# A change to a kernel

A Trainium2 kernel in raw Bass. Each change is traced through the code before it is run; then its result is given, and at the end why.

## The inputs

From the reference program:

~~~python
kernel_name = 'mk_vit_tower_cls_d2_tok_img1024_r4_274b4b'
~~~

The reference program's inputs, by name, type and shape:

~~~text
x: float32 [64, 3, 64, 64]
cls_tok: float32 [1, 1, 256]
L0_tok_W: float32 [768, 256]
L0_attn_Wr: float32 [256, 256]
L0_attn_Wk: float32 [256, 256]
L0_attn_Wv: float32 [256, 256]
L0_attn_Wo: float32 [256, 256]
L0_attn_r_mu: float32 [256]
L0_attn_k_mu: float32 [256]
L0_attn_v_mu: float32 [256]
L0_attn_w: float32 [256]
L0_attn_u: float32 [256]
L0_ffn_gate_w: float32 [1024, 256]
L0_ffn_up_w: float32 [1024, 256]
L0_ffn_down_w: float32 [256, 1024]
L0_ffn_s_in: float32 [1]
L0_ffn_s_in_down: float32 [1]
L1_attn_Wq: float32 [256, 1024]
L1_attn_Wk: float32 [256, 1024]
L1_attn_Wv: float32 [256, 1024]
L1_attn_Wo: float32 [1024, 256]
L1_attn_bo: float32 [256]
L1_ffn_gate_w: float32 [64, 256]
L1_ffn_gate_b: float32 [64]
L1_ffn_w1: float32 [64, 176, 256]
L1_ffn_w2: float32 [64, 256, 176]
L1_ffn_w3: float32 [64, 176, 256]
L1_ffn_ws1: float32 [352, 256]
L1_ffn_ws2: float32 [256, 352]
L1_ffn_ws3: float32 [352, 256]
~~~

## The kernel

This version passes the check below. Parts that the changes do not touch are left out, as marked.

~~~python
from contextlib import ExitStack
import concourse.bass as bass
from concourse import mybir
F32 = mybir.dt.float32
BF16 = mybir.dt.bfloat16
F32R = mybir.dt.float32r
I32 = mybir.dt.int32
U32 = mybir.dt.uint32
ALU = mybir.AluOpType
ACT = mybir.ActivationFunctionType
AX = mybir.AxisListType
RMAX = bass.bass_isa.ReduceOp.max
P = 128
B, T, D = 64, 17, 256
N = B * T
NT = -(-N // P)
DC = D // P
CH = 4
CW = N // CH
CB = B // CH
PF = 768 // P
I0 = 1024
IC = I0 // P
BLK = 16
NBW = 2048 // BLK
NHB = I0 // BLK
E_MAGIC = 2.0 ** 20
Q_MAGIC = 2.0 ** 22
Q_FLOOR = Q_MAGIC * (1.0 + 2.0 ** -7)
# ... lines 30 to 33 left out
GT = 16
GW = 4 * T
SLOT = 32
# ... lines 37 to 42 left out
def rows(t):
    return min(P, N - t * P)
def bc(ap, axis, n):
    a = ap.unsqueeze(axis)
    shape = list(a.shape)
    shape[axis] = n
    return a.broadcast_to(shape)
# ... lines 50 to 69 left out
    def cut(self, shape, dt=F32):
        n = 1
        for x in shape[1:]:
            n *= x
        words = n if dt != BF16 else -(-n // 2)
        a = self.tile[0:shape[0], self.at:self.at + words]
        self.at += words
        assert self.at <= self.words, (self.at, self.words)
        if dt != F32:
            a = a.bitcast(dt)[:, 0:n]
        if len(shape) == 3:
            a = a.rearrange("p (a b) -> p a b", a=shape[1])
        if len(shape) == 4:
            a = a.rearrange("p (a b c) -> p a b c", a=shape[1], b=shape[2])
        return a
def build(nc, A, out):
    with ExitStack() as ctx:
# ... lines 87 to 92 left out
        ps = ctx.enter_context(nc.psum_tensor("ps", [P, 8, 512], F32))
# ... lines 94 to 97 left out
        ident_bf = sb("ident_bf", [P, P], BF16)
        stats = sb("stats", [P, NT, 6])
        mv = sb("mv", [P, NT, 2])
# ... lines 101 to 105 left out
        wT = [sb("wgT", [P, DC, I0], BF16), sb("wuT", [P, DC, I0], BF16), sb("wdT", [P, IC, D], BF16)]
        gsc = sb("gsc", [P, 5])
        gs6 = sb("gs6", [P, 5])
        gin = sb("gin", [P, 5])
        gil = sb("gil", [P, 5])
        alp = sb("alp", [P, 3])
# ... lines 112 to 115 left out
        before = sb("before", [P, P], BF16)
# ... lines 117 to 121 left out
        reg1 = Region(early.enter_context(nc.sbuf_tensor("region1", [P, R1W], F32)), R1W)
# ... lines 123 to 127 left out
        wraw = [reg1.cut([P, 2048]) for _ in range(3)]
# ... lines 129 to 131 left out
        wsc = reg1.cut([P, 3, NBW])
        wscm = reg1.cut([P, NBW], BF16)
        wscb = reg1.cut([P, NBW], BF16)
        R2W = 28000
        reg2 = Region(early.enter_context(nc.sbuf_tensor("region2", [P, R2W], F32)), R2W)
# ... lines 137 to 146 left out
        mix = [reg2.cut([P, DC, N]) for _ in range(3)]
# ... lines 148 to 154 left out
        sA = [reg2.cut([P, N]) for _ in range(2)]
        sB = [reg2.cut([P, N]) for _ in range(2)]
        reg2.restart()
        xsc = reg2.cut([P, 3, 3 * D])
        xam = reg2.cut([P, NT, D // BLK])
        xss = reg2.cut([P, 3, NT, D // BLK])
        xsm = reg2.cut([P, NT, D // BLK], BF16)
        xsb = reg2.cut([P, NT, D // BLK], BF16)
# ... lines 163 to 176 stand in the diff
        vT = reg2.cut([P, B, SLOT])
        vp = [reg2.cut([P, GT, P]) for _ in range(2)]
        sc = reg2.cut([P, 2 * GT, SLOT])
        prT = reg2.cut([P, 2 * GT, SLOT])
        pbd = [reg2.cut([P, 2 * GT, GW]) for _ in range(2)]
        attnT = reg2.cut([P, HP, N])
# ... lines 183 to 187 left out
        wpair = [reg1.cut([P, 3, DC, P]) for _ in range(2)]
# ... lines 189 to 191 left out
        shared_w = [reg1.cut([P, DC, SI]) for _ in range(2)]
# ... lines 193 to 198 left out
        w13 = [reg1.cut([P, DC, 2 * EI]) for _ in range(4)]
        w2 = [reg1.cut([EH, 2, D]) for _ in range(4)]
# ... lines 201 to 218 left out
        shg = [reg2.cut([P, CW]) for _ in range(3)]
        shu = [reg2.cut([P, CW]) for _ in range(3)]
        onehot = [reg2.cut([P, CAP, NT], BF16) for _ in range(2)]
        cols = [reg2.cut([P, NT, 5], BF16) for _ in range(2)]
        slw = [reg2.cut([P, 1]) for _ in range(4)]
        slf = [reg2.cut([P, 1]) for _ in range(4)]
        sld = [reg2.cut([P, 1]).bitcast(U32) for _ in range(4)]
        sli = [reg2.cut([P, 1]).bitcast(U32) for _ in range(4)]
        xb = [reg2.cut([P, D]) for _ in range(4)]
        es = [reg2.cut([P, EI]) for _ in range(2)]
# ... lines 229 to 281 left out
        ln_tr, ln_nT = ({k: sem(f"{x}{k}") for k in (0, 2, 3)} for x in ("ln_tr", "ln_nT"))
# ... lines 283 to 294 left out
        s_wdiv = sem("s_wdiv")
# ... lines 296 to 298 left out
        s_hdiv = sem("s_hdiv")
        s_habs = sem("s_habs")
# ... lines 301 to 306 left out
        s_wq = sem("s_wq")
        s_alp = sem("s_alp")
        s_wtr = sem("s_wtr")
        s_wT = sem("s_wT")
# ... lines 311 to 313 left out
        s_gu = sem("s_gu")
        s_gate = sem("s_gate")
        s_hid = sem("s_hid")
        s_hq = sem("s_hq")
        s_htr = sem("s_htr")
        s_hqT = sem("s_hqT")
        s_down = sem("s_down")
        s_h2 = sem("s_h2")
# ... lines 322 to 394 left out
        LN_PARTS = [(0, 6), (6, NT)]
        RKV = [(1, 0), (2, 0), (1, 1), (2, 1), (0, 0), (0, 1)]
        MIXED = {1: 2, 2: 4, 0: 6}
        wqb = [wq4, wq4b, wq4]
        groups = [(0, 2), (2, 4), (4, 6), (6, 8), (8, 9)]
        @block.sync
        def _(sp):
# ... lines 402 to 423 left out
            sp.wait_ge(s_wT, 6)
# ... lines 425 to 443 left out
            for t in range(NT):
                sp.wait_ge(ln_xn[3], t + 1)
                sp.dma_start(x_rows[t * P:t * P + rows(t), :], xn[0:rows(t), t, :]).then_inc(s_xrow, 16)
# ... lines 447 to 477 left out
        def _(pool):
# ... lines 479 to 481 left out
            nc.gpsimd.memset(mv[:, :, :], 1.0).then_inc(s_const, 1)
# ... lines 483 to 487 left out
            nc.gpsimd.tensor_copy(ident_bf[:, :], ident[:, :]).then_inc(s_ident, 1)
# ... lines 489 to 493 left out
            def ln(k, part):
                a, b = LN_PARTS[part]
                pool.wait_ge(ln_pow, 2 * k + part + 1)
# ... lines 497 to 517 left out
            pool.wait_ge(s_down, NT)
# ... lines 519 to 521 left out
            nc.gpsimd.memset(sc[:, :, T:SLOT], 0.0).then_inc(s_zero, 1)
# ... lines 523 to 526 left out
            nc.gpsimd.tensor_tensor(h[:, :, :], h[:, :, :], bc(bo, 1, NT), ALU.add).then_inc(s_hbo, 1)
# ... lines 528 to 559 left out
            def add(e, m):
# ... lines 561 to 566 left out
                nc.gpsimd.indirect_dma_start(
                    out=y_rows[m % 2], out_offset=bass.IndirectOffsetOnAxis(ap=sld[m], axis=0), in_=yb[m], in_offset=None,
                    bounds_check=last_row, oob_is_err=False, compute_op=ALU.add).then_inc(s_add[m % 2], 16)
            def pool_step(n, m):
                if not isinstance(n, int) or 0 <= n + 3 < E:
                    gather(n + 3, (m + 3) % 4)
                if not isinstance(n, int) or 0 <= n - 2 < E:
                    add(n - 2, (m - 2) % 4)
# ... lines 575 to 577 left out
        def _(pe):
            def ln(k, lo=0, hi=len(groups)):
                pe.wait_ge(s_ident, 2)
                for g in range(lo, hi):
                    a, b = groups[g]
                    pe.wait_ge(ln_xn[k], b)
                    if g >= 2:
                        pe.wait_ge(ln_nT[k] if k < 2 else ln_low[k], g - 1)
                    for t in range(a, b):
                        for c in range(DC):
                            last = nc.tensor.transpose(
                                ps[:, g % 2, c * 256 + (t - a) * P:c * 256 + (t - a) * P + rows(t)],
                                xn[0:rows(t), t, c * P:(c + 1) * P], ident[0:rows(t), 0:rows(t)])
# ... lines 591 to 598 left out
            for t in range(NT):
                if t % 3 == 0:
                    pe.wait_ge(s_patch[t // 3], 16)
                if t >= 8:
                    pe.wait_ge(s_h0, t - 7)
                for c in range(PF):
                    nc.tensor.matmul(ps[0:rows(t), t % 8, 0:D], patch[:, c, t * P:t * P + rows(t)], tokw[:, c, :],
                                     start=(c == 0), stop=False)
                nc.tensor.matmul(ps[0:rows(t), t % 8, 0:D], clsm[:, t * P:t * P + rows(t)], clsr,
# ... lines 608 to 613 stand in the diff
                if o == 0:
                    pe.wait_ge(s_mix, MIXED[s])
                for q in range(CH):
                    b = 2 + n % 6
                    if n >= 6:
                        pe.wait_ge(s_rkv_ev, n - 5)
                    for c in range(DC):
                        mm = nc.tensor.matmul(ps[:, b, 0:CW], rw[:, s, c * D + o * P:c * D + (o + 1) * P],
# ... lines 622 to 640 stand in the diff
                if t < 6:
                    pe.wait_ge(s_rkv_ev, 24)
                else:
                    pe.wait_ge(s_h1, t - 5)
                for c in range(DC):
                    mm = nc.tensor.matmul(ps[0:rows(t), 2 + t % 6, 0:D], vv[:, c, t * P:t * P + rows(t)],
                                          rw[:, 3, c * D:(c + 1) * D], start=(c == 0), stop=(c == DC - 1))
                mm.then_inc(s_wo0, 1)
            def transpose_tokens(g):
                pe.wait_ge(s_xq, g + 1)
                pe.wait_ge(s_wT, 6 if g == 2 else 4)
                bank = ps[:, min(g, 1), :].bitcast(BF16)
                for c in range(DC):
                    for t in range(3 * g, 3 * g + 3):
                        at = c * 3 * P + (t - 3 * g) * P
                        mm = nc.tensor.transpose(bank[:, at:at + rows(t)], xq[0:rows(t), t, c * P:(c + 1) * P],
                                                 ident_bf[0:rows(t), 0:rows(t)])
                mm.then_inc(s_xtr, 1)
            transpose_tokens(0)
            for n in range(NT + 3):
                if n < NT:
# ... lines 662 to 665 left out
                    for m in range(2):
                        if t >= 1:
                            pe.wait_ge((s_gate, s_hid)[m], t)
                        for j in range(2):
                            for c in range(DC):
                                mm = nc.tensor.matmul(ps[0:rows(t), 2 + 2 * m + j, :], xqT[:, c, t * P:t * P + rows(t)],
                                                      wT[m][:, c, j * 512:(j + 1) * 512], start=(c == 0), stop=(c == 1))
                        mm.then_inc(s_gu, 1)
# ... lines 674 to 678 left out
                if n >= 3:
                    t = n - 3
                    pe.wait_ge(s_hq, t + 1)
                    if t >= 1:
                        pe.wait_ge(s_hqT, t)
                    if t == 0:
                        pe.wait_ge(s_wT, 6)
                    bank = ps[:, 6, :].bitcast(BF16)
                    for j in range(IC):
                        mm = nc.tensor.transpose(bank[:, j * P:j * P + rows(t)], hq[t % 4][0:rows(t), j * P:(j + 1) * P],
                                                 ident_bf[0:rows(t), 0:rows(t)])
                    mm.then_inc(s_htr, 1)
                    pe.wait_ge(s_hqT, t + 1)
                    if t >= 2:
                        pe.wait_ge(s_h2, t - 1)
# ... lines 694 to 697 left out
                    mm.then_inc(s_down, 1)
            pe.wait_ge(s_h2, NT)
# ... lines 700 to 751 left out
            pe.wait_ge(ln_low[2], len(groups))
# ... lines 753 to 773 left out
            for q in range(CH):
# ... lines 775 to 779 left out
                if q == 2:
                    ln(3, 3)
                    pe.wait_ge(ln_low[3], len(groups))
# ... lines 783 to 865 left out
            for t in range(NT):
                pe.wait_ge(s_sh_ev, 24) if t < 4 else pe.wait_ge(s_h4, t - 3)
                for ic, (a, b) in enumerate(SIC):
                    mm = nc.tensor.matmul(ps[0:rows(t), t % 4, 0:D], hsh[0:b - a, ic, t * P:t * P + rows(t)],
# ... lines 870 to 874 left out
        def _(act):
            def norm(k, part):
                act.wait_ge(ln_scale, 2 * k + part + 1)
                for t in range(*LN_PARTS[part]):
                    r = slice(0, rows(t))
                    nc.scalar.activation(xn[r, t, :], h[r, t, :], ACT.Identity, scale=rstd[r, t:t + 1],
                                         bias=shift[r, t:t + 1]).then_inc(ln_xn[k], 1)
            def ln(k, lo=0, hi=len(groups)):
                for g in range(lo, hi):
                    a, b = groups[g]
                    act.wait_ge(ln_tr[k], g + 1)
                    w = (b - 1 - a) * P + rows(b - 1)
                    nc.scalar.activation((nT if k < 2 else nTh)[:, :, a * P:a * P + w],
                                         ps[:, g % 2, :].rearrange("p (c n) -> p c n", c=DC)[:, :, 0:w],
                                         ACT.Copy).then_inc(ln_nT[k], 1)
            def weight_size(m):
                act.wait_ge(s_wdiv, m + 1)
                if m == 2:
                    act.wait_ge(s_wtr, 2)
                nc.scalar.activation(wqb[m], wraw[m], ACT.Abs, scale=Q_MAGIC).then_inc(s_wabs, 1)
            for t in range(NT):
                act.wait_ge(s_tokmm, t + 1)
# ... lines 897 to 908 stand in the diff
            for s in (1, 2, 0):
                for c in range(DC):
                    nc.scalar.activation(mix[s][:, c, :].rearrange("p (b t) -> p b t", t=T)[:, :, 1:T],
                                         nT[:, c, :].rearrange("p (b t) -> p b t", t=T)[:, :, 0:T - 1],
                                         ACT.Copy, scale=omu[:, s, c:c + 1]).then_inc(s_shift, 1)
            act.wait_ge(s_rw, 16 * 5)
# ... lines 915 to 920 stand in the diff
                for j in range(2):
                    nc.scalar.activation(d0[:, 2 * o + j, :], msk.rearrange("p b t -> p (b t)"), ACT.Copy,
                                         scale=edec[:, j, o:o + 1]).then_inc(s_d0, 1)
            act.wait_ge(s_yzero, 16)
            act.wait_ge(s_scanz, 1)
            n = 0
            for s, o in RKV:
                for q in range(CH):
                    act.wait_ge(s_rkv, n + 1)
                    src = ps[:, 2 + n % 6, 0:CW]
                    cs = slice(q * CW, (q + 1) * CW)
                    if s == 0:
                        nc.scalar.activation(sig[:, o, cs], src, ACT.Sigmoid).then_inc(s_rkv_ev, 1)
                    elif s == 1:
                        nc.scalar.activation(ekk[:, o, cs], src, ACT.Exp)
                        nc.scalar.activation(
                            dB[:, o, cs].rearrange("p (b t) -> p b t", t=T)[:, :, 2:T],
                            src.rearrange("p (b t) -> p b t", t=T)[:, :, 1:T - 1],
                            ACT.Exp, scale=-1.0).then_inc(s_rkv_ev, 1)
# ... lines 940 to 957 stand in the diff
                act.wait_ge(s_xtr, g + 1)
                w = 2 * P + rows(3 * g + 2)
                nc.scalar.activation(xqT[:, :, g * 3 * P:g * 3 * P + w],
                                     ps[:, min(g, 1), :].bitcast(BF16)[:, 0:6 * P].rearrange(
                                         "p (c n) -> p c n", c=DC)[:, :, 0:w], ACT.Copy).then_inc(s_xqT, 1)
            def token_size(g):
                act.wait_ge(s_xdiv, g + 1)
                nc.scalar.activation(xq[:, 3 * g:3 * g + 3, :].rearrange("p t n -> p (t n)"), xsc[:, g, :], ACT.Abs,
                                     scale=Q_MAGIC).then_inc(s_xabs, 1)
            def hidden_size(t):
# ... lines 968 to 974 stand in the diff
            act.wait_ge(s_alp, 1)
            for n in range(NT + 3):
                if n < NT:
                    r = slice(0, rows(n))
                    act.wait_ge(s_gu, 2 * n + 1)
                    if n >= 2:
                        act.wait_ge(s_hid, n - 1)
                    nc.scalar.activation(gate[n % 2][r, :], ps[r, 2:4, :].rearrange("p a b -> p (a b)"),
                                         ACT.Silu, scale=alp[r, 0:1]).then_inc(s_gate, 1)
# ... lines 984 to 987 left out
                if n == 2:
                    move_weight(2)
                if n >= 3:
                    t = n - 3
                    act.wait_ge(s_htr, t + 1)
                    if t >= 2:
                        act.wait_ge(s_down, t - 1)
                    nc.scalar.activation(hqT[t % 2][:, :, 0:rows(t)],
                                         ps[:, 6, :].bitcast(BF16).rearrange("p (j n) -> p j n", j=IC)[:, :, 0:rows(t)],
                                         ACT.Copy).then_inc(s_hqT, 1)
            norm(2, 0)
            norm(2, 1)
            ln(2)
            def high_part(n, j):
                act.wait_ge(s_wpair[j], 16 * (n // 2 + 1) if isinstance(n, int) else (n - j) * 8 + 16)
                nc.scalar.activation(wpair_h[j], wpair[j], ACT.Copy).then_inc(s_whi, 1)
            def move(n, j):
                first = 0 if isinstance(n, int) and n == 0 else 4 * HPF * n - 8
                if not (isinstance(n, int) and n == HP):
                    for k in range(12):
                        act.wait_ge(s_fill, first + k + 1)
                        q = k % 4
                        src = ps[:, q, 0:CW]
                        if k // 4 == 0:
                            nc.scalar.activation(qT[:, CB * q:CB * (q + 1), 0:T], src.rearrange("p (b t) -> p b t", t=T),
                                                 ACT.Copy, scale=0.125).then_inc(s_evac, 1)
                        elif k // 4 == 1:
                            for hd in range(2):
                                f = slice(DH * hd, DH * hd + DH)
                                ins = nc.scalar.activation(kbd[f, 4 * q:4 * q + 4, hd, :],
                                                           ps[f, q, 0:CW].rearrange("p (g w) -> p g w", w=GW), ACT.Copy)
                            ins.then_inc(s_evac, 1)
                        else:
                            nc.scalar.activation(vT[:, CB * q:CB * (q + 1), 0:T], src.rearrange("p (b t) -> p b t", t=T),
                                                 ACT.Copy).then_inc(s_evac, 1)
                    for g in range(4):
                        act.wait_ge(s_fill, first + 13 + g)
                        nc.scalar.activation(vp[j][:, 4 * g:4 * g + 4, :].rearrange("p a b -> p (a b)"), ps[:, g, :],
                                             ACT.Copy).then_inc(s_evac, 1)
# ... lines 1027 to 1039 left out
                if not (isinstance(n, int) and n == HP):
                    act.wait_ge(s_sub, n + 1)
                    nc.scalar.activation(sc[:, :, 0:T], sc[:, :, 0:T], ACT.Exp).then_inc(s_exp, 1)
            act.wait_ge(s_zero, 3)
            high_part(0, 0)
            for n in range(HP + 1):
                if n + 1 < HP:
                    high_part(n + 1, (n + 1) % 2)
                if n == HP:
# ... lines 1049 to 1051 left out
                    nc.scalar.activation(gate_h, gate_w, ACT.Copy).then_inc(s_shi, 1)
# ... lines 1053 to 1056 left out
            for q in range(CH):
# ... lines 1058 to 1060 left out
                nc.scalar.activation(lgT[:, q * CW:(q + 1) * CW], ps[0:E, 6 + q % 2, 0:CW], ACT.Copy).then_inc(s_lgT, 1)
# ... lines 1062 to 1072 left out
            def act_step(n, m):
                known = isinstance(n, int)
                if not known or 0 <= n + 4 < E:
                    e, k = n + 4, m
                    need(act, s_slots, e - 1)
                    src = prob3[:, e, :, :] if known else prob3[:, bass.ds(e, 1), :, :].rearrange("p e t k -> p (e t) k")
                    nc.scalar.activation(cols[k % 2][:, :, 2:5], src, ACT.Copy).then_inc(s_cols, 1)
                if not known or 0 <= n + 1 < E:
# ... lines 1081 to 1083 left out
                    nc.scalar.activation(xbT_h[k % 2], ps[:, k % 2, 0:2 * P].rearrange("p (c n) -> p c n", c=DC),
                                         ACT.Copy).then_inc(s_xbT, 1)
                    act.wait_ge(s_w13[k], 4 * (e - k) + 16)
                    nc.scalar.activation(w13_h[k % 2], w13[k], ACT.Copy).then_inc(s_w1h, 1)
                if not known or 0 <= n - 1 < E:
# ... lines 1089 to 1091 left out
                    nc.scalar.activation(ehT[k % 2], ps[0:EH, 4, 0:2 * P].rearrange("p (c n) -> p c n", c=2),
                                         ACT.Copy).then_inc(s_ehT, 1)
# ... lines 1094 to 1097 left out
                if not known or 0 <= n - 2 < E:
# ... lines 1099 to 1101 left out
                    nc.scalar.activation(yb[k], ps[:, 5 + 2 * (k % 2), 0:D], ACT.Copy).then_inc(s_yb, 1)
# ... lines 1103 to 1105 left out
        def _(dve):
            chain = [0]
            def link(ins):
                chain[0] += 1
                ins.then_inc(s_dve, 1)
                dve.wait_ge(s_dve, chain[0])
            V = nc.vector
            def ln_stats(t):
                link(V.bn_stats(stats[0:rows(t), t, :], h[0:rows(t), t, :]))
                V.bn_aggr(mv[0:rows(t), t, :], stats[0:rows(t), t, :])
            def mark(ins):
                chain[0] += 1
                ins.then_inc(s_dve, 1)
                return chain[0]
            def after(count):
                dve.wait_ge(s_dve, count)
            def ln_norm(k, part):
                ln_variance(k, part)
                ln_finish(k, part)
            def ln_variance(k, part):
                a, b = LN_PARTS[part]
                link(V.memset(nwt[0:1, 0:1], 0.0))
                V.tensor_scalar(veps[:, a:b], mv[:, a:b, 1], EPS, None, ALU.add).then_inc(ln_pow, 1)
            def ln_finish(k, part):
                a, b = LN_PARTS[part]
                dve.wait_ge(ln_powed, 2 * k + part + 1)
                link(V.tensor_tensor(nwt[:, a:b], rstd[:, a:b], rstd[:, a:b], ALU.mult))
                link(V.tensor_tensor(nwt[:, a:b], nwt[:, a:b], veps[:, a:b], ALU.mult))
                link(V.tensor_scalar(nwt[:, a:b], nwt[:, a:b], -0.5, 1.5, ALU.mult, ALU.add))
                link(V.tensor_tensor(rstd[:, a:b], rstd[:, a:b], nwt[:, a:b], ALU.mult))
                V.scalar_tensor_tensor(out=shift[:, a:b], in0=mv[:, a:b, 0], scalar=-1.0, in1=rstd[:, a:b],
                                       op0=ALU.mult, op1=ALU.mult).then_inc(ln_scale, 1)
            def block_scales(am, sc, low, scb, g):
# ... lines 1139 to 1156 stand in the diff
                link(V.tensor_reduce(am, weight_blocks(wraw[m], m), AX.X, ALU.max, apply_absolute_value=True))
                V.tensor_reduce(wmx[:, m:m + 1], wam[:, m, :], AX.X, ALU.max).then_inc(s_wmx, 1)
            def weight_scales(m):
                dve.wait_ge(s_wmxa, m + 1)
                link(V.reciprocal(gsc[:, m:m + 1], wmx_all[:, m:m + 1]))
# ... lines 1162 to 1183 stand in the diff
            for part, (a, b) in enumerate(LN_PARTS):
                for t in range(a, b):
                    dve.wait_ge(s_h0, t + 1)
                    ln_stats(t)
# ... lines 1188 to 1196 stand in the diff
            dve.wait_ge(s_tokmm, NT)
            for s in range(3):
                V.memset(mix[s].rearrange("p c (b t) -> p (c b) t", t=T)[:, :, 0:1], 0.0).then_inc(s_mixz, 1)
# ... lines 1200 to 1205 stand in the diff
                    dve.wait_ge(s_shift, 2 * i + c + 1)
# ... lines 1207 to 1214 stand in the diff
                dve.wait_ge(s_rkv_ev, (2 * o + 1) * CH)
                done_b = mark(V.tensor_tensor_scan(sB[o], d0[:, 2 * o + 1, :], dB[:, o, :], 0.0, ALU.mult, ALU.add))
                dve.wait_ge(s_rkv_ev, (2 * o + 2) * CH)
                done_a = mark(V.tensor_tensor(dA[:, o, :, 2:T], by_t(ekk[:, o, :])[:, :, 1:T - 1],
                                              by_t(vv[:, o, :])[:, :, 1:T - 1], ALU.mult))
                after(done_b)
                done_b = mark(V.tensor_tensor(sB[o], sB[o], vv[:, o, :], ALU.mult))
                after(done_a)
                done_a = mark(V.tensor_tensor_scan(sA[o], d0[:, 2 * o, :], dA[:, o, :, :].rearrange("p b t -> p (b t)"), 0.0,
                                                   ALU.mult, ALU.add))
                after(done_b)
                link(V.tensor_tensor(by_t(sB[o]), by_t(sB[o]), bc(cnt, 1, B), ALU.add))
                link(V.scalar_tensor_tensor(out=sB[o], in0=sB[o], scalar=eu[:, o:o + 1], in1=ekk[:, o, :],
# ... lines 1228 to 1238 stand in the diff
                f = lambda a: a[:, t, :].rearrange("p t b -> p (t b)")
                x = xn[:, t, :].rearrange("p t (b k) -> p (t b) k", k=BLK)
                dve.wait_ge(ln_xn[1], 3 * g + 3)
                link(V.tensor_reduce(f(xam), x, AX.X, ALU.max, apply_absolute_value=True))
                link(block_scales(f(xam), [f(xss[:, i]) for i in range(3)], f(xsm), f(xsb), 3))
                V.tensor_tensor(xsc[:, g, :].rearrange("p (b k) -> p b k", k=BLK), x, bc(f(xss[:, 2]), 2, BLK),
                                ALU.mult).then_inc(s_xdiv, 1)
            def round_tokens(g):
                t = slice(3 * g, 3 * g + 3)
# ... lines 1248 to 1250 left out
                q = q.rearrange("p (b k) -> p b k", k=BLK)
                V.tensor_tensor(q, q, bc(xsb[:, t, :].rearrange("p t b -> p (t b)"), 2, BLK), ALU.mult).then_inc(s_xq, 1)
            for part, (a, b) in enumerate(LN_PARTS):
                for t in range(a, b):
                    dve.wait_ge(s_wo0, t + 1)
                    V.tensor_tensor(h[0:rows(t), t, :], ps[0:rows(t), 2 + t % 6, 0:D], h[0:rows(t), t, :],
                                    ALU.add).then_inc(s_h1, 1)
                    dve.wait_ge(s_h1, t + 1)
                    ln_stats(t)
                if part == 0:
                    ln_norm(1, 0)
            ln_variance(1, 1)
            token_scales(0)
            ln_finish(1, 1)
            token_scales(1)
            round_tokens(0)
# ... lines 1267 to 1335 stand in the diff
                for g in range(lo, hi):
                    a, b = groups[g]
                    dve.wait_ge(ln_nT[k], g + 1)
                    w = (b - 1 - a) * P + rows(b - 1)
                    V.tensor_tensor(nTl[:, :, a * P:a * P + w],
                                    ps[:, g % 2, :].rearrange("p (c n) -> p c n", c=DC)[:, :, 0:w],
                                    nTh[:, :, a * P:a * P + w].bitcast(F32), ALU.subtract).then_inc(ln_low[k], 1)
            def low_part(n, j):
                dve.wait_ge(s_whi, n + 1)
                V.tensor_tensor(wpair_l[j], wpair[j], wpair_h[j].bitcast(F32), ALU.subtract).then_inc(s_wlo, 1)
            def softmax(n, j):
                for half in range(2):
                    dve.wait_ge(s_qk, 2 * n + half + 1)
                    for hd in range(2):
                        bias = alibi[:, 2 * n + hd, :] if isinstance(n, int) else \
                            alibi[:, bass.ds(2 * n + hd, 1), :].rearrange("p a b -> p (a b)")
                        for q in range(4):
                            r = slice(SLOT * q, SLOT * q + SLOT)
                            s0 = GT * hd + 8 * half
                            last = V.tensor_tensor(
                                sc[r, s0:s0 + 8, 0:T].rearrange("p (a b) t -> p a b t", a=4),
                                ps[r, 4:8, 0:4 * GW].rearrange("p a (b h t) -> p a b h t", b=2, h=2)[
                                    :, :, :, hd, q * T:(q + 1) * T],
                                bc(bc(bias[r, :], 1, 2), 1, 4), ALU.add)
                    last.then_inc(s_ext, 1)
                dve.wait_ge(s_ext, 2 * n + 2)
                s = sc[:, :, 0:T]
                V.tensor_reduce(smx, s, AX.X, ALU.max).then_inc(s_att, 1)
                dve.wait_ge(s_att, 5 * n + 1)
                V.tensor_tensor(s, s, bc(smx, 2, T), ALU.subtract).then_inc(s_sub, 1)
                dve.wait_ge(s_exp, n + 1)
                V.tensor_reduce(ssum, s, AX.X, ALU.add).then_inc(s_att, 1)
                dve.wait_ge(s_att, 5 * n + 2)
                V.reciprocal(ssum, ssum).then_inc(s_att, 1)
                dve.wait_ge(s_att, 5 * n + 3)
                V.tensor_tensor(s, s, bc(ssum, 2, T), ALU.mult).then_inc(s_att, 1)
                dve.wait_ge(s_att, 5 * n + 4)
                need(dve, s_spread, 4 * n)
                V.transpose(prT.rearrange("p a b -> p (a b)"), sc.rearrange("p a b -> p (a b)")).then_inc(s_prT, 1)
                dve.wait_ge(s_prT, n + 1)
                V.engine_nop().then_inc(s_att, 1)
            low_parts(2, 0, len(groups))
# ... lines 1378 to 1385 left out
            for k in range(2):
                V.tensor_tensor(shared_l[k], shared_w[k], shared_h[k].bitcast(F32), ALU.subtract)
            V.tensor_tensor(gate_l, gate_w, gate_h.bitcast(F32), ALU.subtract).then_inc(s_slo, 1)
            dve.wait_ge(s_hbo, 1)
            for part, (a, b) in enumerate(LN_PARTS):
                for t in range(a, b):
                    dve.wait_ge(s_proj, t + 1)
                    V.tensor_tensor(h[0:rows(t), t, :], ps[0:rows(t), 4 + t % 4, 0:D], h[0:rows(t), t, :],
                                    ALU.add).then_inc(s_h3, 1)
# ... lines 1395 to 1406 left out
            V.tensor_tensor(lg, lg, bc(gmx, 2, E), ALU.subtract).then_inc(s_glg, 1)
# ... lines 1408 to 1440 left out
            def dve_step(n, m):
                known = isinstance(n, int)
                if not known or 0 <= n + 3 < E:
                    e, k = n + 3, (m + 3) % 4
                    dve.wait_ge(s_slots, e + 1)
                    V.tensor_reduce(slf[k], ps[:, 6, 0:2], AX.X, ALU.add).then_inc(s_slf, 1)
                    need(dve, s_eh, e - 3)
                    V.tensor_reduce(slw[k], ps[:, 6, 2:5], AX.X, ALU.add).then_inc(s_sldec, 1)
                    dve.wait_ge(s_slf, e + 1)
                    V.tensor_scalar(sli[k], slf[k], float(SKIP), None, ALU.add).then_inc(s_id, 1)
                if not known or 0 <= n + 4 < E:
# ... lines 1452 to 1454 left out
                    V.tensor_tensor(onehot[k % 2], slot1[:, :, :], bc(row, 1, CAP), ALU.is_equal).then_inc(s_oneh, 1)
                if not known or 0 <= n + 1 < E:
# ... lines 1457 to 1459 left out
                    V.tensor_tensor(xbT_l[k % 2], ps[:, k % 2, 0:2 * P].rearrange("p (c n) -> p c n", c=DC),
                                    xbT_h[k % 2].bitcast(F32), ALU.subtract).then_inc(s_xbl, 1)
                    dve.wait_ge(s_w1h, e + 1)
                    V.tensor_tensor(w13_l[k], w13[k], w13_h[k % 2].bitcast(F32), ALU.subtract).then_inc(s_w1l, 1)
# ... lines 1464 to 1472 left out
            for t in range(NT):
                dve.wait_ge(s_z, t + 1)
                V.tensor_tensor(h[0:rows(t), t, :], ps[0:rows(t), t % 4, 0:D], h[0:rows(t), t, :],
                                ALU.add).then_inc(s_h4, 1)
# ... lines 1477 to 1530 left out
~~~

## The check

Each version is built for the chip and then run in the instruction-level simulator with its race detector on. The run must end, and the outputs must be finite and agree with the reference within bounds. A version can fail by a data race, a semaphore race, a deadlock, NaN or inf, wrong values, a read of memory that it has not written, or a refusal by the build. The simulator fills memory that was never written with NaN and refuses most reads of bytes that still belong to an earlier tile.

## Change 1, to the kernel above

~~~diff
--- before.py
+++ after.py
@@ -163,14 +163,13 @@
         xq = reg2.cut([P, NT, D], BF16)
         xqT = reg2.cut([P, DC, N], BF16)
         gate = [reg2.cut([P, I0]) for _ in range(2)]
-        hid = [reg2.cut([P, I0]) for _ in range(3)]
+        hid = [reg2.cut([P, I0]) for _ in range(4)]
         hq = [reg2.cut([P, I0], BF16) for _ in range(4)]
         hqT = [reg2.cut([P, IC, P], BF16) for _ in range(2)]
-        ham = [reg2.cut([P, NHB]) for _ in range(2)]
-        hss = [reg2.cut([P, 3, NHB]) for _ in range(2)]
-        hsm = [reg2.cut([P, NHB], BF16) for _ in range(2)]
-        hsb = [reg2.cut([P, NHB], BF16) for _ in range(2)]
-        hneg = [reg2.cut([P, NHB], BF16) for _ in range(2)]
+        ham = [reg2.cut([P, 2, NHB]) for _ in range(2)]
+        hss = [reg2.cut([P, 3, 2 * NHB]) for _ in range(2)]
+        hsm = [reg2.cut([P, 2 * NHB], BF16) for _ in range(2)]
+        hsb = [reg2.cut([P, 2 * NHB], BF16) for _ in range(2)]
         reg2.restart()
         qT = reg2.cut([P, B, SLOT])
         kbd = reg2.cut([P, GT, 2, GW])
@@ -608,6 +607,20 @@
                                  start=False, stop=True).then_inc(s_tokmm, 1)
             pe.wait_ge(s_h0, NT)
             ln(0)
+            def transpose_weight(m):
+                pe.wait_ge(s_wq, m + 1)
+                for c in range(2):
+                    k = 2 * m + c
+                    if k >= 2:
+                        pe.wait_ge(s_wT, k - 1)
+                    bank = ps[:, k % 2, :].bitcast(BF16)
+                    for j in range(8):
+                        src = wqb[m][:, j * D + c * P:j * D + (c + 1) * P] if m < 2 else \
+                            wqb[m][:, c * I0 + j * P:c * I0 + (j + 1) * P]
+                        mm = nc.tensor.transpose(bank[:, j * P:(j + 1) * P], src, ident_bf[:, :])
+                    mm.then_inc(s_wtr, 1)
+            pe.wait_ge(ln_nT[0], len(groups))
+            transpose_weight(0)
             pe.wait_ge(s_rw, 16 * 5)
             n = 0
             for s, o in RKV:
@@ -622,19 +635,6 @@
                                               mix[s][:, c, q * CW:(q + 1) * CW], start=(c == 0), stop=(c == DC - 1))
                     mm.then_inc(s_rkv, 1)
                     n += 1
-            def transpose_weight(m):
-                pe.wait_ge(s_wq, m + 1)
-                for c in range(2):
-                    k = 2 * m + c
-                    if k >= 2:
-                        pe.wait_ge(s_wT, k - 1)
-                    bank = ps[:, k % 2, :].bitcast(BF16)
-                    for j in range(8):
-                        src = wqb[m][:, j * D + c * P:j * D + (c + 1) * P] if m < 2 else \
-                            wqb[m][:, c * I0 + j * P:c * I0 + (j + 1) * P]
-                        mm = nc.tensor.transpose(bank[:, j * P:(j + 1) * P], src, ident_bf[:, :])
-                    mm.then_inc(s_wtr, 1)
-            transpose_weight(0)
             transpose_weight(1)
             pe.wait_ge(s_y0, 2)
             for t in range(NT):
@@ -897,12 +897,11 @@
                 nc.scalar.activation(h[0:rows(t), t, :], ps[0:rows(t), t % 8, 0:D], ACT.Copy).then_inc(s_h0, 1)
                 if t == 3:
                     weight_size(0)
-                if t == 6:
-                    norm(0, 0)
+            norm(0, 0)
             ln(0, 0, 3)
+            weight_size(1)
             norm(0, 1)
             ln(0, 3)
-            weight_size(1)
             act.wait_ge(ln_nT[0], len(groups))
             act.wait_ge(s_omu, 1)
             act.wait_ge(s_mixz, 3)
@@ -915,6 +914,16 @@
             nc.scalar.activation(edec[:, 0, :], rvec[:, 3, :], ACT.Exp, scale=-1.0).then_inc(s_edec, 1)
             nc.scalar.activation(edec[:, 1, :], rvec[:, 3, :], ACT.Exp).then_inc(s_edec, 1)
             nc.scalar.activation(eu, rvec[:, 4, :], ACT.Exp).then_inc(s_edec, 1)
+            def move_weight(m):
+                for k in (2 * m, 2 * m + 1):
+                    act.wait_ge(s_wtr, k + 1)
+                    bank = ps[:, k % 2, :].bitcast(BF16)
+                    if m < 2:
+                        nc.scalar.activation(wT[m][:, k % 2, :], bank, ACT.Copy).then_inc(s_wT, 1)
+                    else:
+                        nc.scalar.activation(wT[2][:, :, (k % 2) * P:(k % 2 + 1) * P],
+                                             bank.rearrange("p (j n) -> p j n", j=IC), ACT.Copy).then_inc(s_wT, 1)
+            move_weight(0)
             act.wait_ge(s_edec, 3)
             act.wait_ge(s_msk, 4)
             for o in range(DC):
@@ -940,18 +949,8 @@
                     else:
                         nc.scalar.activation(vv[:, o, cs], src, ACT.Copy).then_inc(s_rkv_ev, 1)
                     n += 1
-            def move_weight(m):
-                for k in (2 * m, 2 * m + 1):
-                    act.wait_ge(s_wtr, k + 1)
-                    bank = ps[:, k % 2, :].bitcast(BF16)
-                    if m < 2:
-                        nc.scalar.activation(wT[m][:, k % 2, :], bank, ACT.Copy).then_inc(s_wT, 1)
-                    else:
-                        nc.scalar.activation(wT[2][:, :, (k % 2) * P:(k % 2 + 1) * P],
-                                             bank.rearrange("p (j n) -> p j n", j=IC), ACT.Copy).then_inc(s_wT, 1)
-            move_weight(0)
+            weight_size(2)
             move_weight(1)
-            weight_size(2)
             norm(1, 0)
             norm(1, 1)
             def move_tokens(g):
@@ -968,7 +967,7 @@
                 act.wait_ge(s_hdiv, t + 1)
                 if t >= 4:
                     act.wait_ge(s_htr, t - 3)
-                nc.scalar.activation(hq[t % 4], hid[t % 3], ACT.Abs, scale=Q_MAGIC).then_inc(s_habs, 1)
+                nc.scalar.activation(hq[t % 4], hid[t % 4], ACT.Abs, scale=Q_MAGIC).then_inc(s_habs, 1)
             for g in range(3):
                 token_size(g)
             move_tokens(0)
@@ -1139,18 +1138,21 @@
                 link(V.tensor_scalar(sc[0], am, gs6[:, g:g + 1], 448.0, ALU.mult, ALU.min))
                 link(V.tensor_scalar(low, sc[0], 2.0 ** -6, None, ALU.max))
                 link(V.scalar_tensor_tensor(out=sc[1], in0=low, scalar=E_MAGIC, in1=sc[0], op0=ALU.mult, op1=ALU.add))
-                link(V.scalar_tensor_tensor(out=scb, in0=low, scalar=-E_MAGIC, in1=sc[1], op0=ALU.mult, op1=ALU.add))
+                link(V.scalar_tensor_tensor(out=scb, in0=low, scalar=E_MAGIC, in1=sc[1], op0=ALU.mult, op1=ALU.subtract))
                 link(V.tensor_scalar(sc[2], scb, gil[:, g:g + 1], 1e-24, ALU.mult, ALU.max))
-                link(V.reciprocal(sc[2], sc[2]))
-                return V.tensor_scalar(scb, scb, -1.0, None, ALU.mult)
+                return V.reciprocal(sc[2], sc[2])
             def round_fp4(x, q):
                 link(V.scalar_tensor_tensor(out=x, in0=q, scalar=Q_FLOOR, in1=x, op0=ALU.max, op1=ALU.add))
                 link(V.scalar_tensor_tensor(out=q, in0=q, scalar=Q_FLOOR, in1=x, op0=ALU.max, op1=ALU.subtract))
                 link(V.tensor_scalar(q, q, 6.0, -6.0, ALU.min, ALU.max))
             def weight_blocks(x, m):
                 return x.rearrange("p (j k b) -> p j b k", j=2, k=BLK) if m == 2 else x.rearrange("p (b k) -> p b k", k=BLK)
-            def weight_spread(x, m):
-                return bc(x.rearrange("p (j b) -> p j b", j=2), 3, BLK) if m == 2 else bc(x, 2, BLK)
+            def weight_divide(x, scale, m):
+                if m == 2:
+                    x = x.rearrange("p (j k b) -> p j k b", j=2, k=BLK)
+                    return V.tensor_tensor(x, x, bc(scale.rearrange("p (j b) -> p j b", j=2), 2, BLK), ALU.mult)
+                x = x.rearrange("p (b k) -> p b k", k=BLK)
+                return V.tensor_tensor(x, x, bc(scale, 2, BLK), ALU.mult)
             def weight_maxima(m):
                 dve.wait_ge(s_qw[m], 16)
                 am = wam[:, m, :].rearrange("p (j b) -> p j b", j=2) if m == 2 else wam[:, m, :]
@@ -1162,22 +1164,20 @@
                 link(V.tensor_scalar(gsc[:, m:m + 1], gsc[:, m:m + 1], 448.0 * 6.0, None, ALU.mult))
                 link(V.tensor_scalar(gs6[:, m:m + 1], gsc[:, m:m + 1], 1.0 / 6.0, None, ALU.mult))
                 link(V.reciprocal(gin[:, m:m + 1], gsc[:, m:m + 1]))
-                link(V.tensor_scalar(gil[:, m:m + 1], gin[:, m:m + 1], 1.0 - 2.0 ** -23, None, ALU.mult))
+                link(V.tensor_scalar(gil[:, m:m + 1], gin[:, m:m + 1], -(1.0 - 2.0 ** -23), None, ALU.mult))
                 link(block_scales(wam[:, m, :], [wsc[:, i, :] for i in range(3)], wscm, wscb, m))
-                x = weight_blocks(wraw[m], m)
-                V.tensor_tensor(x, x, weight_spread(wsc[:, 2, :], m), ALU.mult).then_inc(s_wdiv, 1)
+                weight_divide(wraw[m], wsc[:, 2, :], m).then_inc(s_wdiv, 1)
             def round_weight(m):
                 dve.wait_ge(s_wabs, m + 1)
                 round_fp4(wraw[m], wqb[m])
-                q = weight_blocks(wqb[m], m)
-                V.tensor_tensor(q, q, weight_spread(wscb, m), ALU.mult).then_inc(s_wq, 1)
+                weight_divide(wqb[m], wscb, m).then_inc(s_wq, 1)
             dve.wait_ge(s_const, 4)
             V.memset(zeros, 0.0).then_inc(s_zeros, 1)
             V.memset(xn[:, NT - 1, :], 0.0)
             V.memset(h[64:128, NT - 1, :], 0.0)
             dve.wait_ge(s_gs, 16)
             link(V.reciprocal(gin[:, 3:5], gsc[:, 3:5]))
-            link(V.tensor_scalar(gil[:, 3:5], gin[:, 3:5], 1.0 - 2.0 ** -23, None, ALU.mult))
+            link(V.tensor_scalar(gil[:, 3:5], gin[:, 3:5], -(1.0 - 2.0 ** -23), None, ALU.mult))
             link(V.tensor_scalar(gs6[:, 3:5], gsc[:, 3:5], 1.0 / 6.0, None, ALU.mult))
             weight_maxima(0)
             weight_scales(0)
@@ -1188,9 +1188,10 @@
                     if t == 2:
                         weight_maxima(1)
                         round_weight(0)
-                    if t == 5:
-                        weight_scales(1)
                 ln_norm(0, part)
+                if part == 0:
+                    weight_scales(1)
+            weight_maxima(2)
             dve.wait_ge(s_rw, 16 * 5)
             link(V.tensor_scalar(omu, rvec[:, 0:3, :], -1.0, 1.0, ALU.mult, ALU.add))
             V.engine_nop().then_inc(s_omu, 1)
@@ -1200,6 +1201,7 @@
             link(V.memset(dA.rearrange("p c b t -> p (c b) t")[:, :, 0:2], 0.0))
             dve.wait_ge(s_yzero, 16)
             V.memset(dB.rearrange("p c (b t) -> p (c b) t", t=T)[:, :, 0:2], 0.0).then_inc(s_scanz, 1)
+            round_weight(1)
             dve.wait_ge(s_mixz, 3)
             for i, s in enumerate((1, 2, 0)):
                 for c in range(DC):
@@ -1207,8 +1209,7 @@
                     V.scalar_tensor_tensor(out=mix[s][:, c, :], in0=nT[:, c, :], scalar=rvec[:, s, c:c + 1],
                                            in1=mix[s][:, c, :], op0=ALU.mult, op1=ALU.add).then_inc(s_mix, 1)
             dve.wait_ge(s_msk, 4)
-            round_weight(1)
-            weight_maxima(2)
+            weight_scales(2)
             by_t = lambda a: a.rearrange("p (b t) -> p b t", t=T)
             for o in range(DC):
                 dve.wait_ge(s_d0, 4)
@@ -1228,11 +1229,12 @@
                                             op0=ALU.mult, op1=ALU.mult))
                 after(done_a)
                 link(V.tensor_tensor(sA[o], sA[o], sB[o], ALU.add))
-            weight_scales(2)
             for o in range(DC):
                 dve.wait_ge(s_rkv_ev, (5 + o) * CH)
                 V.tensor_tensor(vv[:, o, :], sA[o], sig[:, o, :], ALU.mult).then_inc(s_y0, 1)
+            round_weight(2)
             link(V.tensor_tensor(alp[:, 0:1], gin[:, 3:4], gin[:, 0:1], ALU.mult))
+            link(V.tensor_tensor(alp[:, 2:3], gin[:, 4:5], gin[:, 2:3], ALU.mult))
             V.tensor_tensor(alp[:, 1:2], gin[:, 3:4], gin[:, 1:2], ALU.mult).then_inc(s_alp, 1)
             def token_scales(g):
                 t = slice(3 * g, 3 * g + 3)
@@ -1267,69 +1269,91 @@
             token_scales(2)
             round_tokens(1)
             round_tokens(2)
-            round_weight(2)
-            link(V.tensor_tensor(alp[:, 2:3], gin[:, 4:5], gin[:, 2:3], ALU.mult))
-            for n in range(NT + 5):
-                scales, rounding, adding = n < NT, 0 <= n - 1 < NT, 0 <= n - 4 < NT
-                if scales:
-                    am, (a0, a1, a2) = ham[n % 2], [hss[n % 2][:, i, :] for i in range(3)]
-                    low, sb8, v, r = hsm[n % 2], hsb[n % 2], hid[n % 3], slice(0, rows(n))
-                    dve.wait_ge(s_gate, n + 1)
-                    dve.wait_ge(s_gu, 2 * n + 2)
-                    V.scalar_tensor_tensor(out=v[r, :], in0=ps[r, 4:6, :].rearrange("p a b -> p (a b)"), scalar=alp[r, 1:2],
-                                           in1=gate[n % 2][r, :], op0=ALU.mult, op1=ALU.mult).then_inc(s_hid, 1)
-                if adding:
-                    t = n - 4
-                    u = slice(0, rows(t))
-                    dve.wait_ge(s_down, t + 1)
-                    V.scalar_tensor_tensor(out=h[u, t, :], in0=ps[u, 7 if t % 2 else 0, 0:D], scalar=alp[u, 2:3],
-                                           in1=h[u, t, :], op0=ALU.mult, op1=ALU.add).then_inc(s_h2, 1)
-                if scales:
-                    dve.wait_ge(s_hid, n + 1)
-                    done_s = mark(V.tensor_reduce(am, v.rearrange("p (k b) -> p b k", k=BLK), AX.X, ALU.max,
-                                                  apply_absolute_value=True))
-                if adding:
-                    dve.wait_ge(s_h2, t + 1)
-                    done_a = mark(V.bn_stats(stats[u, t, :], h[u, t, :]))
-                if rounding:
-                    w = n - 1
-                    x, q = hid[w % 3], hq[w % 4]
-                    dve.wait_ge(s_habs, w + 1)
+            def hidden(t):
+                r = slice(0, rows(t))
+                dve.wait_ge(s_gate, t + 1)
+                dve.wait_ge(s_gu, 2 * t + 2)
+                V.scalar_tensor_tensor(out=hid[t % 4][r, :], in0=ps[r, 4:6, :].rearrange("p a b -> p (a b)"),
+                                       scalar=alp[r, 1:2], in1=gate[t % 2][r, :], op0=ALU.mult,
+                                       op1=ALU.mult).then_inc(s_hid, 1)
+                dve.wait_ge(s_hid, t + 1)
+            def hidden_maxima(t, am):
+                link(V.tensor_reduce(am, hid[t % 4].rearrange("p (k b) -> p b k", k=BLK), AX.X, ALU.max,
+                                     apply_absolute_value=True))
+            def divide_hidden(t, inv):
+                v = hid[t % 4].rearrange("p (k b) -> p k b", k=BLK)
+                V.tensor_tensor(v, v, bc(inv, 1, BLK), ALU.mult).then_inc(s_hdiv, 1)
+            def scale_hidden(t, neg):
+                q = hq[t % 4].rearrange("p (k b) -> p k b", k=BLK)
+                V.tensor_tensor(q, q, bc(neg, 1, BLK), ALU.mult).then_inc(s_hq, 1)
+            def add_down(t):
+                u = slice(0, rows(t))
+                dve.wait_ge(s_down, t + 1)
+                V.scalar_tensor_tensor(out=h[u, t, :], in0=ps[u, 7 if t % 2 else 0, 0:D], scalar=alp[u, 2:3],
+                                       in1=h[u, t, :], op0=ALU.mult, op1=ALU.add).then_inc(s_h2, 1)
+                dve.wait_ge(s_h2, t + 1)
+                ln_stats(t)
+            for n in range(0, NT + 5, 2):
+                fresh = [t for t in (n, n + 1) if t < NT]
+                old = [t for t in (n - 2, n - 1) if 0 <= t < NT]
+                i = n // 2 % 2
+                a0, a1, a2 = (hss[i][:, j, 0:NHB * len(fresh)] for j in range(3))
+                low, neg = (x[i][:, 0:NHB * len(fresh)] for x in (hsm, hsb))
+                for t in fresh:
+                    hidden(t)
+                    hidden_maxima(t, ham[i][:, t - n, :])
+                    if 0 <= t - 5 < NT:
+                        add_down(t - 5)
+                if not fresh:
+                    for t in range(n - 5, min(n - 3, NT)):
+                        add_down(t)
+                if fresh:
+                    done_s = mark(V.tensor_scalar(a0, ham[i].rearrange("p a b -> p (a b)")[:, 0:NHB * len(fresh)],
+                                                  gs6[:, 4:5], 448.0, ALU.mult, ALU.min))
+                for t in old[0:1]:
+                    x, q = hid[t % 4], hq[t % 4]
+                    dve.wait_ge(s_habs, t + 1)
                     done_r = mark(V.scalar_tensor_tensor(out=x, in0=q, scalar=Q_FLOOR, in1=x, op0=ALU.max, op1=ALU.add))
-                if scales:
-                    after(done_s)
-                    done_s = mark(V.tensor_scalar(a0, am, gs6[:, 4:5], 448.0, ALU.mult, ALU.min))
-                if adding:
-                    after(done_a)
-                    V.bn_aggr(mv[u, t, :], stats[u, t, :])
-                if scales:
+                if fresh:
                     after(done_s)
                     done_s = mark(V.tensor_scalar(low, a0, 2.0 ** -6, None, ALU.max))
-                if rounding:
+                for t in old[0:1]:
                     after(done_r)
                     done_r = mark(V.scalar_tensor_tensor(out=q, in0=q, scalar=Q_FLOOR, in1=x, op0=ALU.max, op1=ALU.subtract))
-                if scales:
+                if fresh:
                     after(done_s)
                     done_s = mark(V.scalar_tensor_tensor(out=a1, in0=low, scalar=E_MAGIC, in1=a0, op0=ALU.mult, op1=ALU.add))
-                if rounding:
+                for t in old[0:1]:
                     after(done_r)
                     done_r = mark(V.tensor_scalar(q, q, 6.0, -6.0, ALU.min, ALU.max))
-                if scales:
+                if fresh:
                     after(done_s)
-                    done_s = mark(V.scalar_tensor_tensor(out=sb8, in0=low, scalar=-E_MAGIC, in1=a1, op0=ALU.mult, op1=ALU.add))
-                if rounding:
+                    done_s = mark(V.scalar_tensor_tensor(out=neg, in0=low, scalar=E_MAGIC, in1=a1, op0=ALU.mult,
+                                                         op1=ALU.subtract))
+                for t in old[0:1]:
                     after(done_r)
-                    q = q.rearrange("p (k b) -> p k b", k=BLK)
-                    V.tensor_tensor(q, q, bc(hneg[w % 2], 1, BLK), ALU.mult).then_inc(s_hq, 1)
-                if scales:
+                    scale_hidden(t, hsb[1 - i][:, 0:NHB])
+                if fresh:
                     after(done_s)
-                    done_s = mark(V.tensor_scalar(a2, sb8, gil[:, 4:5], 1e-24, ALU.mult, ALU.max))
-                    done_n = mark(V.tensor_scalar(hneg[n % 2], sb8, -1.0, None, ALU.mult))
+                    done_s = mark(V.tensor_scalar(a2, neg, gil[:, 4:5], 1e-24, ALU.mult, ALU.max))
+                for t in old[1:2]:
+                    x, q = hid[t % 4], hq[t % 4]
+                    dve.wait_ge(s_habs, t + 1)
+                    done_r = mark(V.scalar_tensor_tensor(out=x, in0=q, scalar=Q_FLOOR, in1=x, op0=ALU.max, op1=ALU.add))
+                if fresh:
                     after(done_s)
-                    link(V.reciprocal(a2, a2))
-                    v = v.rearrange("p (k b) -> p k b", k=BLK)
-                    V.tensor_tensor(v, v, bc(a2, 1, BLK), ALU.mult).then_inc(s_hdiv, 1)
-                if n - 4 == LN_PARTS[0][1]:
+                    done_s = mark(V.reciprocal(a2, a2))
+                for t in old[1:2]:
+                    after(done_r)
+                    done_r = mark(V.scalar_tensor_tensor(out=q, in0=q, scalar=Q_FLOOR, in1=x, op0=ALU.max, op1=ALU.subtract))
+                for t in fresh:
+                    after(done_s)
+                    divide_hidden(t, a2[:, NHB * (t - n):NHB * (t - n + 1)])
+                for t in old[1:2]:
+                    after(done_r)
+                    link(V.tensor_scalar(q, q, 6.0, -6.0, ALU.min, ALU.max))
+                    scale_hidden(t, hsb[1 - i][:, NHB:2 * NHB])
+                if n == 10:
                     ln_norm(2, 0)
             ln_norm(2, 1)
             def low_parts(k, lo, hi):
~~~

### Trace

**Step 1. The diff, hunk by hunk.**
- Region 2: `hid` goes to 4 buffers; `ham`, `hss`, `hsm`, `hsb` double in width; `hneg` is gone.
- PE: `transpose_weight(0)` moves ahead of the RKV loop behind `ln_nT[0]`; banks 0 and 1; `s_wq`, `s_wT`, `s_wtr`.
- ACT: `norm(0, 0)` leaves the token loop, `weight_size(1)` goes between the halves of ln(0), `move_weight(0)` goes before the d0 work, `weight_size(2)` before `move_weight(1)`. `hidden_size` indexes `hid[t % 4]`.
- DVE `block_scales`: sign folded into `scb` and `gil`; `weight_divide` replaces `weight_spread`.
- DVE order: `weight_scales(1)`, `weight_maxima(2)`, `round_weight(1)`, `weight_scales(2)`, `round_weight(2)` and `alp[:, 2:3]` move.
- DVE hidden loop: rewritten to two tokens per trip, with `hidden`, `add_down`, `s_hid`, `s_hdiv`, `s_hq`, `s_h2`.

**Step 2. Space.** The layout of region 2 that holds `hid`, in words: 2304+144+432+72+72+1152+1088 = 5264 before `gate`; gate 2048, hid 4096, hq 2048, hqT 1024, then 256+768+128+128. The end is near 15760, under `R2W = 28000`.

**Step 3. Sign.** Is the scale still positive under the reciprocal? `scb = low*E_MAGIC - sc[1]` is minus the rounded scale. `gil` is now `-(1.0 - 2.0 ** -23)` times gin, in both places that write it, so `scb * gil` is positive before `max 1e-24`. The later multiply wants the negative, which the old code made with `-1.0`. The values agree.

**Step 4. `weight_divide` shapes.** For m == 2, x is viewed as p j k b and the scale, p (j b), gets a dimension at axis 2, giving p j k b. This is the old p j b k product with two axes exchanged. For m < 2 it is unchanged.

**Step 5. Shared `wscb` and `wq4`.** `wscb` is written by `weight_scales(m)` and read by `round_weight(m)`. The DVE order is scales 0, round 0, scales 1, round 1, scales 2, round 2, and the `link` waits on later DVE instructions in between cover each read before the next write. `wqb[2]` is `wq4`: ACT writes it after `act.wait_ge(s_wtr, 2)`, so both transposes of weight 0 are complete.

**Step 6. Early phase: can engines block each other?** DVE at t == 2 needs s_wabs 1; ACT gives it after s_h0 4, having s_wdiv 1. DVE then finishes part 0 and gives ln_scale 1 and s_wdiv 2. ACT does norm(0,0), and PE's groups 0 to 2 need ln_xn 6. `weight_size(1)` has s_wdiv 2. PE reaches `transpose_weight(0)` with ln_nT 5, so banks 0 and 1 are evacuated. `move_weight(0)` then sees s_wtr 1 and 2 with no wait on mix. `round_weight(1)` has s_wabs 2. `weight_size(2)` needs s_wdiv 3, issued before the scans. The Pool lines that raise s_wmxa are left out; the maxima only come earlier than before. No cycle shows among the printed lines.

**Step 7. Hidden loop, first trips.** NT = ceil(1088/128) = 9, so `range(0, NT + 5, 2)` gives n = 0, 2, 4, 6, 8, 10, 12.
n = 0: fresh [0, 1], old []. `hidden(1)` needs s_gate 2, s_gu 4. The ACT lines that call `hidden_size` (984 to 987) are left out, so their lag is not known; with a lag of one token, gate 1 is issued before hidden_size(0).
n = 2: fresh [2, 3], old [0, 1]; s_hq reaches 2, s_hdiv 4.
n = 4: fresh [4, 5], old [2, 3]. At t = 5, `0 <= t - 5` holds: `add_down(0)`, s_down 1, s_h2 becomes 1.

**Step 8. Middle and late trips.** n = 6: t = 6 gives `add_down(1)`, t = 7 gives `add_down(2)`; s_h2 is 3. PE's `pe.wait_ge(s_h2, t - 1)` for t = 3 and 4 needs 2 and 3, which are met.
n = 8: `fresh = [t for t in (n, n + 1) if t < NT]` is [8] alone, since 9 is excluded. t = 8 gives `add_down(3)`; s_h2 is 4. The iteration that would have given `add_down(4)` is t = 9, and it does not exist.

**Step 9. Does the tail branch make up for token 4?** For n = 10, fresh is empty and the branch is `for t in range(n - 5, min(n - 3, NT))`, that is range(5, 7): tokens 5 and 6. For n = 12 it is range(7, 9): tokens 7 and 8. The list of calls is 0, 1, 2, 3, 5, 6, 7, 8. Token 4 is never added.

**Step 10. What the gap does to the counts.** At n = 10 DVE enters `add_down(5)`. It waits `s_down` 6. PE's down for t = 5 needs hq 6 (given at n = 6, where old covers 4 and 5) and s_h2 4 (met), so s_down can reach 6. The add raises s_h2 from 4 to 5. Then comes `dve.wait_ge(s_h2, t + 1)` with t + 1 = 6. Only `add_down` raises s_h2 in the printed code, on this same DVE queue, behind this wait. The value stays at 5. DVE stops.

**Step 11. Are other engines able to release it?** PE for t = 6 needs s_h2 5, which it gets; for t = 7 it needs 6, and never gets it. It would also need s_hq 9 for token 8, whose rounding lies behind DVE's wait. Even without the inner wait, `pe.wait_ge(s_h2, NT)` wants 9 and only eight calls exist. Pool waits `s_down, NT`. Nothing resolves.

**Step 12. Remaining places.** hid with 4 slots: hidden(4) rewrites slot 0 after token 0's rounding at n = 2, whose accesses to the slot `after(done_r)` covers, and ACT's read of it was awaited by s_habs. Token 8 has 64 rows, and `hidden_maxima` reads slot 0 in full; rows 64 to 127 hold token 4's old finite data. `hsb[1 - i]` at n = 8 (i = 0) reads index 1, written at n = 6; it agrees. `hid` full rows of tokens 0 to 3 are all written. `alp[:, 2:3]` is linked and followed by the s_alp increment.

**Step 13. Weighing.** One fault is found and it does not depend on the schedule: the odd NT leaves `add_down(4)` uncalled, and the wait for s_h2 6 sees 5. A wrong value for token 4 would come later and is not reached. Unseen lag in the ACT loop could only bring an earlier stall of the same class. The forecast is a hang in the hidden phase.

Verdict before the run: it deadlocks (chance of passing: 3 in 100).

### Result

The version deadlocked.

~~~text
DeadlockException: Deadlock detected!
simulate(): machine quiescent with 41 timeline(s) still parked — deadlock:
  core 0 I-1050: parked on SemWait { wait: SyncWait { sync_type: semaphore, id: 166, ant_name: Some("s_h2"), wait_mode: sem_ge_imm, wait_value: Some(6), wait_reg: None }, receive_overhead_ns: 29 }
  core 0 I-266: parked on SemWait { wait: SyncWait { sync_type: semaphore, id: 116, ant_name: Some("ln_pow"), wait_mode: sem_ge_imm, wait_value: Some(5), wait_reg: None }, receive_overhead_ns: 35 }
[cut]
~~~

## Trying a fix

Steps 8 to 10 found it: `add_down(5)` waits on `s_h2` for 6 after `add_down(4)` was skipped; I-266, on `ln_pow` for 5, is Pool behind it. The message is cut. Pairing `add_down(t - 5)` with both trip positions supplies it.

~~~diff
--- before.py
+++ after.py
@@ -1300,12 +1300,10 @@
                 a0, a1, a2 = (hss[i][:, j, 0:NHB * len(fresh)] for j in range(3))
                 low, neg = (x[i][:, 0:NHB * len(fresh)] for x in (hsm, hsb))
-                for t in fresh:
-                    hidden(t)
-                    hidden_maxima(t, ham[i][:, t - n, :])
+                for t in (n, n + 1):
+                    if t < NT:
+                        hidden(t)
+                        hidden_maxima(t, ham[i][:, t - n, :])
                     if 0 <= t - 5 < NT:
                         add_down(t - 5)
-                if not fresh:
-                    for t in range(n - 5, min(n - 3, NT)):
-                        add_down(t)
                 if fresh:
                     done_s = mark(V.tensor_scalar(a0, ham[i].rearrange("p a b -> p (a b)")[:, 0:NHB * len(fresh)],
~~~

The calls become 0 to 8 in order, nine in all, so `s_h2` reaches NT. `add_down(4)` at n = 8 needs `s_down` 5, for which `s_hq` 5 came at n = 6 and `s_h2` 3 earlier. PE overwrites bank 0 for token 6 only after `s_h2` 5. No space changes. The remaining risk is a fault in the later phases, where region 2 is reused over the wider `hid`; `s_down` 9 covers its last accesses. Chance of passing: 88 in 100.

The patched version passed the check.

The run confirms that nine adds complete the program; the patched version was not run on a chip. The patch cures the fault and gives up nothing of the change. What the try says of bank 0 rests in part on left-out lines: PE's down matmuls stand in lines 694 to 697, and the printed code shows the bank only in the read by `add_down`. Its sentence on `s_down` 9 likewise rests in part on left-out Pool lines after `pool.wait_ge(s_down, NT)`. An `add_down(n - 4)` in the branch of a single fresh token would also serve. I-1050 is parked on `s_h2` for 6: the message names no engine, and PE's `pe.wait_ge(s_h2, t - 1)` at t = 7 waits for the same value as `add_down(5)`.

## Why change 1 failed

The deciding rule is that a wait for at least a count passes only if enough increments can come without passing that wait; the code and the message settle it. Before the change the loop took one token per trip, and `adding` was `0 <= n - 4 < NT` over `range(NT + 5)`, so every token met its add once, whether `NT` was odd or even. A chip would hang too: the Trainium skill's page on debugging hangs lists unsatisfiable semaphore waits as a cause. Not run there.

The trace in hindsight. The forecast was right, by the real cause. Steps 8 to 10 decided it, and they hold.

Step 6 is loose in "the maxima only come earlier than before": none comes later, but only `weight_maxima(2)` moves earlier, while `weight_maxima(0)` and `weight_maxima(1)` stay in place. Nothing hangs on it.

Step 6 also rested on the left-out Pool lines, and step 7 on a guessed lag of one token for `hidden_size`. The patched version completes with both unchanged, so neither stalls the run.

To carry over. When a loop over tokens is regrouped in pairs with a lag and a separate tail, list by hand every index that each branch handles for the actual, here odd, token count, and compare the number of increments ahead of each wait with its value.
